# A change to a kernel

A Trainium2 kernel in raw Bass. Each change is traced through the code before it is run; then its result is given, and at the end why.

## The inputs

From the reference program:

~~~python
kernel_name = 'mk_macaron_d1_jaxref_r8_b701f2'
~~~

The reference program's inputs, by name, type and shape:

~~~text
L0_attn_x: float32 [16, 256, 128]
L0_attn_Wq: float32 [128, 512]
L0_attn_Wkv: float32 [128, 128]
L0_attn_Wo: float32 [512, 128]
L0_attn_norm_w: float32 [128]
L0_attn_norm_b: float32 [128]
L0_attn_out_norm_w: float32 [128]
L0_attn_out_norm_b: float32 [128]
L0_ffn_norm1_w: float32 [128]
L0_ffn_norm2_w: float32 [128]
L0_ffn_Wq: float32 [128, 128]
L0_ffn_Wdkv: float32 [64, 128]
L0_ffn_Wuk: float32 [128, 64]
L0_ffn_Wuv: float32 [128, 64]
L0_ffn_Wo: float32 [128, 128]
L0_ffn_ln_g: float32 [64]
L0_ffn_ln_b: float32 [64]
L0_ffn_gate_w: float32 [4, 128]
L0_ffn_gate_b: float32 [4]
L0_ffn_W1: float32 [4, 512, 128]
L0_ffn_b1: float32 [4, 512]
L0_ffn_W2: float32 [4, 128, 512]
L0_ffn_b2: float32 [4, 128]
~~~

## The kernel

This version passes the check below. Parts that the changes do not touch are left out, as marked.

~~~python
from contextlib import ExitStack
import concourse.bass as bass
import numpy as np
from concourse import mybir
F32 = mybir.dt.float32
F32R = mybir.dt.float32r
BF16 = mybir.dt.bfloat16
ALU = mybir.AluOpType
ACT = mybir.ActivationFunctionType
AX = mybir.AxisListType
P = 128
NB, SEQ, D = 16, 256, 128
NT = NB * SEQ // P
# ... lines 14 to 19 stand in the diff
AH, AD = 8, 64
EPS5, EPS6 = 1e-5, 1e-6
BIG = 1e30
GRP = 4
MSCALE = float(MD) ** -0.5
# ... lines 25 to 27 left out
def due(count):
    return max(count, 0) if is_int(count) else count
def value(eng, count):
    return due(count) if is_int(count) else eng.to_reg(count)
def cols(start, size):
    return slice(start, start + size) if is_int(start) else bass.ds(start, size)
def words(view):
    return view.bitcast(F32)
class Tiles:
    pass
def setup_phase(nc, T, A, sem):
    loaded = {name: sem(f"load_{name}") for name in ("x", "small", "w1", "w2")}
    step = sem("setup_step")
    zeroed = sem("setup_zeroed")
    tiles = ExitStack()
    def own(name, shape, dt=F32):
# ... lines 44 to 47 left out
    rows = own("rows", [GR, 2 + 2 * NE])
# ... lines 49 to 51 left out
    small = [
        (T.norm1, A["norm1"]), (T.wdkv, A["wdkv"]), (T.wq, A["wq"]), (T.wq_swap, A["wq_swap"]),
        (T.ln_g, A["ln_g"]), (T.ln_b, A["ln_b"]), (T.wuk, A["wuk"]), (T.wuk_swap, A["wuk_swap"]),
        (T.wuv, A["wuv"]), (T.wo, A["wo"]), (T.cos, A["cos"]), (T.sin, A["sin"]),
        (T.norm2, A["norm2"]), (T.gate, A["gate"]), (T.gate_b, A["gate_b"].to_broadcast([P, NE])),
        (rows, A["gate_sel"]),
        (T.awq, A["awq"]), (T.awk, A["awk"]), (T.awv, A["awv"]), (T.awo, A["awo"]),
# ... lines 59 to 64 stand in the diff
        def _(sp):
            sp.dma_start(T.X[:, :].rearrange("p (t d) -> p t d", d=D),
                         A["x"].rearrange("b (k p) d -> p (b k) d", p=P)).then_inc(loaded["x"], 16)
            sp.dma_start(w1[:, :], A["w1"]).then_inc(loaded["w1"], 16)
            sp.dma_start(w2[:, :], A["w2"]).then_inc(loaded["w2"], 16)
            sp.wait_ge(loaded["x"], 16)
# ... lines 71 to 78 left out
        def _(pool):
# ... lines 80 to 82 left out
            pool.memset(T.neg[:, :, :], 0.0).then_inc(zeroed, 1)
            pool.wait_ge(zeroed, 1)
            for m in (T.ident, T.ident_bf):
                pool.affine_select(out=m[:, :], in_=m[:, :], compare_op=ALU.not_equal, fill=1.0, base=0,
# ... lines 87 to 113 stand in the diff
            dve.tensor_copy(T.b2_rows[:, :], part[:, HID:HID + D])
# ... lines 115 to 130 stand in the diff
        self.bn = sem("mla_bn")
        self.stats = sem("mla_stats")
        self.veps = sem("mla_veps")
        self.rnorm = sem("mla_rnorm")
        self.u = sem("mla_u")
        self.turn = {k: sem(f"mla_{k}_ready") for k, _ in MISC_TURNS}
        self.taken = {k: sem(f"mla_{k}_taken") for k, _ in MISC_TURNS}
# ... lines 138 to 141 left out
        self.latn = sem("mla_latn")
        self.rot = sem("mla_rot")
# ... lines 144 to 150 stand in the diff
        self.mx_done = [sem(f"mla_mx_done{v}") for v in range(MX_BANKS)]
        self.st_full = [sem(f"mla_st_full{s}") for s in range(ST_BANKS)]
        self.exp = [sem(f"mla_exp{s}") for s in range(ST_BANKS)]
# ... lines 154 to 157 left out
def mla_phase(nc, T, S, base):
    tiles = ExitStack()
    with tiles:
        def sb(name, shape, dt=F32):
            return tiles.enter_context(nc.sbuf_tensor(f"mla{base}_{name}", shape, dt))
# ... lines 163 to 175 left out
        latn = sb("latn", [P, KT, LAT])
        latT = sb("latT", [LAT, SEQ])
# ... lines 178 to 185 stand in the diff
        mt_lo = sb("mt_lo", [MH, SEQ], F32R)
        pr = sb("pr", [P, RING, 512])
        ot = sb("ot", [P, 2, GRP, SEQ])
# ... lines 189 to 205 stand in the diff
            here = [(k, i + o) for k, o in MISC_TURNS if ok(i + o)]
            at = [k for k, _ in here].index(kind)
            if at:
                return here[at - 1]
            if is_int(i):
                old = [(k, i - 1 + o) for k, o in MISC_TURNS if ok(i - 1 + o)]
                return old[-1] if old else None
            return MISC_TURNS[-1][0], i + (MISC_TURNS[-1][1] - 1)
        first = 3 if base == 0 else 1
        def run(eng, iteration):
            for i in range(-3, first):
                iteration(i, i % 2)
            pairs = (NB - 3 - first) // 2
            with eng.Fori(0, pairs) as j:
                iteration(j * 2 + first, 1)
                iteration(j * 2 + (first + 1), 0)
            for i in range(2 * pairs + first, NB + 1):
# ... lines 223 to 245 stand in the diff
            def scale_factors(b):
                count0 = value(pool, n(b))
                count1 = value(pool, n(b - 1))
# ... lines 249 to 252 left out
                pool.tensor_scalar(veps[:, 1, :], mv[:, :, 1], 1.0 + EPS6, EPS5 * EPS6,
                                   ALU.mult, ALU.add).then_inc(S.veps, 1)
                pool.wait_ge(S.veps, due(n(b)))
                pool.tensor_tensor(rs[:, :, :], veps[:, :, :], T.neghalf[:, :, 0:KT], ALU.pow).then_inc(S.rnorm, 1)
            def latent_factors(b):
                count0 = value(pool, n(b))
                count1 = value(pool, n(b - 1))
                pool.wait_ge(T.made, 1)
                pool.wait_ge(S.lat_stats, count0)
                pool.wait_ge(S.latn, count1)
# ... lines 263 to 278 stand in the diff
                pool.wait_ge(T.made, 1)
                pool.wait_ge(S.exp[s % ST_BANKS], count0)
# ... lines 281 to 284 left out
                ins = pool.affine_select(out=view, in_=view, compare_op=ALU.is_ge, fill=0.0, base=0,
                                         pattern=[[0, view.shape[1]], [1, P]], channel_multiplier=-1)
                if s % 3 == 2:
                    ins.then_inc(S.masked[s // 3], 1)
            def iteration(i, par):
# ... lines 290 to 302 stand in the diff
        def _(act):
            def copy_out(kind, b, dst, src, func=ACT.Copy, **kw):
                act.wait_ge(S.turn[kind], due(n(b)))
                act.activation(dst, src, func, **kw).then_inc(S.taken[kind], 1)
            def exponentials(b, s):
                act.wait_ge(S.st_full[s % ST_BANKS], due(nu(b, s, ST_BANKS)))
                if s >= RING:
                    act.wait_ge(S.ov_full[(s - RING) // 3], due(n(b)))
# ... lines 311 to 322 stand in the diff
                        act.wait_ge(S.turn["q"], due(n(i + 1)))
                        copy_out("un_t", i + 2, unT[:, :], misc[:, 0:SEQ], scale=T.norm1[:, 0:1])
                    if s == 2 and ok(i - 1):
                        take_products(i - 1, 3, 1 - par)
                    if s == 4 and ok(i + 2):
                        act.wait_ge(S.turn["v"], due(n(i + 1)))
                        copy_out("latent_t", i + 2, latT[:, :], misc[0:LAT, 0:SEQ], ACT.Identity,
# ... lines 330 to 351 stand in the diff
        @block.vector
        def _(dve):
            def row_stats(b):
                for k in range(KT):
                    ins = dve.bn_stats(st6[:, k, :], X[:, cols(b * SEQ + k * D, D)])
                ins.then_inc(S.bn, 1)
                count0 = value(dve, n(b))
                dve.wait_ge(T.made, 1)
                dve.wait_ge(S.bn, count0)
                for k in range(KT):
                    ins = dve.bn_aggr(mv[:, k, :], st6[:, k, :])
                ins.then_inc(S.stats, 1)
            def norm_rows(b):
                dve.wait_ge(S.rnorm, due(n(b)))
                dve.wait_ge(S.turn["un_t"], due(n(b - 1)))
                for k in range(KT):
                    at = cols(b * SEQ + k * D, D)
                    dve.tensor_scalar(U[:, at], X[:, at], mv[:, k, 0:1], rs[:, 0, k:k + 1],
                                      ALU.subtract, ALU.mult)
                    ins = dve.tensor_scalar(un[:, k, :], X[:, at], mv[:, k, 0:1], rs[:, 1, k:k + 1],
                                            ALU.subtract, ALU.mult)
                ins.then_inc(S.u, 1)
            def latent_stats(b):
                dve.wait_ge(S.turn["latent"], due(n(b)))
                dve.tensor_copy(lat[:, :, :], misc[:, 0:KT * LAT].rearrange("p (k c) -> p k c", k=KT))\
                    .then_inc(S.taken["latent"], 1)
                dve.wait_ge(S.taken["latent"], due(n(b)))
# ... lines 379 to 387 left out
            def norm_latents(b):
                dve.wait_ge(S.lat_rnorm, due(n(b)))
                dve.wait_ge(S.turn["latent_t"], due(n(b - 1)))
                for k in range(KT):
                    ins = dve.tensor_scalar(latn[:, k, :], lat[:, k, :], lmv[:, k, 0:1], lrs[:, k:k + 1],
                                            ALU.subtract, ALU.mult)
# ... lines 394 to 400 stand in the diff
            def place_values(b, buf):
                dve.wait_ge(S.taken["v"], due(n(b)))
                dve.wait_ge(S.ov_full[GRP - 1], due(n(b - 2)))
                dve.tensor_copy(va[buf][:, :, :, 0:MD], vst[:, :, :, :]).then_inc(S.va, 1)
            def norm_heads(b, k):
                kind = f"head_t{k}"
                heads = misc[:, :].rearrange("p (h c) -> p h c", c=MW)
                dve.wait_ge(S.turn[kind], due(n(b)))
                dve.reciprocal(rec[:, k, :], heads[:, :, MD]).then_inc(S.recip[k], 1)
                dve.wait_ge(S.recip[k], due(n(b)))
                dve.wait_ge(S.turn["out_t"], due(n(b - 1)))
                dve.tensor_tensor(on[:, k, :, :], heads[:, :, 0:MD],
                                  rec[:, k, :].unsqueeze(2).to_broadcast([P, MH, MD]), ALU.mult)\
                    .then_inc(S.taken[kind], 1)
            def maxima(b, v):
# ... lines 416 to 458 stand in the diff
            def turn(kind, b, buf):
                if kind == "un_t":
                    pe.wait_ge(S.u, due(n(b)))
                    for k in range(KT):
                        ins = pe.transpose(misc[:, k * P:(k + 1) * P], un[:, k, :], T.ident[:, :])
                elif kind == "latent":
                    pe.wait_ge(S.taken["un_t"], due(n(b)))
# ... lines 466 to 475 left out
                elif kind == "k":
                    pe.wait_ge(S.taken["latent_t"], due(n(b)))
# ... lines 478 to 491 left out
                elif kind == "out_t":
                    pe.wait_ge(S.taken["head_t0"], due(n(b)))
                    pe.wait_ge(S.taken["head_t1"], due(n(b)))
# ... lines 495 to 497 left out
                elif kind == "wo":
                    pe.wait_ge(S.taken["out_t"], due(n(b)))
# ... lines 500 to 502 left out
                else:
                    pe.wait_ge(S.mx_done[(SLOTS - 1) % MX_BANKS], due(nu(b, SLOTS - 1, MX_BANKS)))
                    for k in range(KT):
                        ins = pe.transpose(misc[0:MH, k * P:(k + 1) * P], mx[:, k, :], T.ident[:, :])
# ... lines 507 to 513 stand in the diff
                heads = [4 * g + 2 * part, 4 * g + 2 * part + 1] if part < 2 else [4 * g + m for m in range(4)]
                t0 = 0 if part < 2 else P
# ... lines 516 to 537 stand in the diff
            def value_products(b, g, buf):
                if g == 0:
                    pe.wait_ge(S.va, due(n(b)))
# ... lines 541 to 545 left out
                for kt in range(KT):
                    for m in range(GRP):
                        h = 4 * g + m
                        s = 3 * g + (m // 2 if kt == 0 else 2)
                        size = SEQ - kt * P
                        at = (m % 2 if kt == 0 else m) * size
                        ins = pe.matmul(ov[g % 2][MW * m:MW * (m + 1), kt * P:SEQ], va[buf][:, kt, h, :],
                                        pr[:, s % RING, at:at + size], start=(kt == 0), stop=(kt == KT - 1),
                                        skip_group_check=True)
# ... lines 555 to 562 stand in the diff
                            free = value(pe, n(prev[1])) if prev else None
                            if kind == "latent_t":
                                pe.wait_ge(T.made, 1)
                            if prev:
                                pe.wait_ge(S.taken[prev[0]], free)
# ... lines 568 to 577 stand in the diff
                        if ok(i + off):
                            value_products(i + off, g, (par + off) % 2)
            run(pe, iteration)
CT = 4
CN = CT * P
NC = NT // CT
# ... lines 584 to 587 left out
GR = 3 * NE
class MoeSems:
    def __init__(self, sem):
# ... lines 591 to 598 left out
        self.xt = sem("moe_xt")
# ... lines 600 to 615 left out
def moe_phase(nc, T, S, base, out=None):
    tiles = ExitStack()
    with tiles:
        def sb(name, shape, dt=F32):
            return tiles.enter_context(nc.sbuf_tensor(f"moe{base}_{name}", shape, dt))
# ... lines 621 to 645 left out
        X, U = T.X, T.U
        def ok(c):
            return not is_int(c) or 0 <= c < NC
        def n(c):
            return c + (base + 1)
        def m(c, q):
            return (c + base) * (NQ // HR) + (q // HR + 1)
        def run(eng, iteration):
            first = 3 if base == 0 else 1
# ... lines 655 to 663 left out
        def _(sp):
            if out is None:
                return
            rows = out.rearrange("(c b) (k p) d -> c p (b k) d", p=P, b=NB // NC)
            for c in range(NC):
                sp.wait_ge(S.x, n(c))
                sp.dma_start(rows[c], X[:, c * CN:(c + 1) * CN].rearrange("p (t d) -> p t d", d=D))\
                    .then_inc(S.stored, 16)
            sp.wait_ge(S.stored, 16 * NC)
# ... lines 673 to 717 left out
        def _(dve):
# ... lines 719 to 740 left out
            def choose(c):
                def step(k):
# ... lines 743 to 752 left out
                dve.wait_ge(S.pick, step(3))
                dve.tensor_copy(seen[:, :, 1], eq[:, :, 0]).then_inc(S.pick, 1)
                for e in (1, 2):
                    dve.wait_ge(S.pick, step(3 + e))
                    dve.tensor_tensor(seen[:, :, e + 1], seen[:, :, e], eq[:, :, e], ALU.max)\
                        .then_inc(S.pick, 1)
                dve.wait_ge(S.pick, step(6))
# ... lines 760 to 763 left out
            def finish(c):
                dve.wait_ge(S.yt_ready, due(n(c)))
                at = cols(c * CN, CN)
                dve.tensor_tensor(total[:, :], yt[:, :], U[:, at], ALU.add).then_inc(S.sum, 1)
# ... lines 768 to 791 left out
        def _(pe):
# ... lines 793 to 816 left out
            def iteration(i, par):
                for q in range(NQ):
# ... lines 819 to 838 left out
                    if q == 8 and ok(i + 1):
                        c = i + 1
                        pe.wait_ge(S.xt, due(n(c)))
# ... lines 842 to 853 left out
PR4 = 4
PAIRS = AH // 2
# ... lines 856 to 863 stand in the diff
        self.stats = sem("mqa_stats")
        self.sum_eps = sem("mqa_sum_eps")
# ... lines 866 to 868 left out
        self.turn = {k: sem(f"mqa_{k}_ready") for k, _ in MISC_ORDER}
        self.taken = {k: sem(f"mqa_{k}_taken") for k, _ in MISC_ORDER}
# ... lines 871 to 876 left out
        self.mx = [sem(f"mqa_mx{n}") for n in range(2)]
# ... lines 878 to 892 left out
def mqa_phase(nc, T, S):
    tiles = ExitStack()
    with tiles:
        def sb(name, shape, dt=F32):
            return tiles.enter_context(nc.sbuf_tensor(f"mqa_{name}", shape, dt))
# ... lines 898 to 927 left out
        qp = [pb(f"q{n}") for n in range(2)]
        misc = pb("misc")
        block = tiles.enter_context(nc.Block("mqa"))
        X = T.X
        def ok(b):
            return not is_int(b) or 0 <= b < NB
        def n(b):
            return b + 1
        def nh(b, h):
# ... lines 937 to 941 left out
        def before(i, kind):
            here = [(k, i + o) for k, o in MISC_ORDER if ok(i + o)]
            at = [k for k, _ in here].index(kind)
# ... lines 945 to 950 left out
        def run(eng, iteration):
            first = 3
# ... lines 953 to 960 left out
        def take(eng, copy, b, h):
            eng.wait_ge(S.pt_full[h % 2], due(nh(b, h)))
            if h >= PR4:
                eng.wait_ge(S.ov_full[(h - PR4) // 2 % 2], due(np_(b, (h - PR4) // 2)))
            else:
                eng.wait_ge(S.ov_full[(h + AH - PR4) // 2 % 2], due(np_(b - 1, (h + AH - PR4) // 2)))
            copy(pt[:, h % PR4, :, :].rearrange("p t q -> p (t q)"), ptp[:, :]).then_inc(S.pt_sb[h % 2], 1)
        @block.gpsimd
        def _(pool):
# ... lines 970 to 988 left out
            def finish(b):
                pool.wait_ge(S.o_norm, due(n(b)))
                row = lambda t: t[:, :].unsqueeze(1).to_broadcast([P, KT, D])
# ... lines 992 to 995 left out
                at = cols(b * SEQ, SEQ)
# ... lines 997 to 1016 left out
        def _(act):
# ... lines 1018 to 1040 left out
            def iteration(i, par):
                for s in range(AH):
# ... lines 1043 to 1069 left out
                    if s in PAIR_SLOTS:
                        off, p = PAIR_SLOTS[s]
# ... lines 1072 to 1075 left out
        def _(dve):
            def row_stats(b):
                for k in range(KT):
                    ins = dve.bn_stats(st6[:, k, :], X[:, cols(b * SEQ + k * D, D)])
                ins.then_inc(S.bn, 1)
                count0 = value(dve, n(b))
                dve.wait_ge(T.made, 1)
                dve.wait_ge(S.bn, count0)
                for k in range(KT):
                    ins = dve.bn_aggr(mv[:, k, :], st6[:, k, :])
                ins.then_inc(S.stats, 1)
            def norm_rows(b):
                dve.wait_ge(S.rnorm, due(n(b)))
                dve.wait_ge(S.turn["xt"], due(n(b - 1)))
                for k in range(KT):
                    ins = dve.tensor_scalar(xn[:, k, :], X[:, cols(b * SEQ + k * D, D)], mv[:, k, 0:1],
                                            rs[:, k:k + 1], ALU.subtract, ALU.mult)
                ins.then_inc(S.xn, 1)
# ... lines 1094 to 1108 left out
            def out_rows(b):
                dve.wait_ge(S.turn["wo"], due(n(b)))
                dve.tensor_copy(o_sb[:, :, :].rearrange("p k d -> p (k d)"), misc[:, 0:KT * D])\
                    .then_inc(S.taken["wo"], 1)
                dve.wait_ge(S.taken["wo"], due(n(b)))
# ... lines 1114 to 1129 left out
            def iteration(i, par):
                for s in range(AH):
                    if ok(i):
                        maximum(i, s)
                    if s == 3 and ok(i + 1):
# ... lines 1135 to 1137 left out
                        dve.scalar_tensor_tensor(k_lo[buf][:, :], misc[:, 0:SEQ], ASCALE,
                                                 k_hi[buf][:, :].bitcast(F32), op0=ALU.mult, op1=ALU.subtract)\
                            .then_inc(S.taken["kv"], 1)
# ... lines 1141 to 1160 left out
        def _(pe):
            def scores(b, h, buf):
                s = h % 2
                pe.wait_ge(S.q, due(nq(b, h // 2)))
                if h == 0:
                    pe.wait_ge(S.taken["kv"], due(n(b)))
                pe.wait_ge(S.exp[s], due(nh(b, h) - 1))
                for t in range(KT):
# ... lines 1169 to 1171 left out
                    ins = pe.matmul(out, q, k_hi[buf][:, :], start=False, stop=(t == KT - 1),
                                    skip_group_check=True)
                ins.then_inc(S.s_full[s], 1)
            def transposes(b, h):
                s = h % 2
                pe.wait_ge(S.pn[s], due(nh(b, h)))
                pe.wait_ge(S.pt_sb[1 - s], due(nh(b, h - 1) if h else nh(b - 1, AH - 1)))
                for kt in range(KT):
                    for t in range(KT):
                        at = kt * SEQ + t * P
# ... lines 1182 to 1184 left out
            def value_products(b, p, buf):
                for s in range(2):
                    pe.wait_ge(S.pt_sb[s], due(nh(b, 2 * p + s)))
                pe.wait_ge(S.ov_sb[p % 2], due(np_(b, p) - 1))
                for kt in range(KT):
                    for m in range(2):
                        ins = pe.matmul(ovp[p % 2][AD * m:AD * (m + 1), 0:SEQ], vals[buf][:, kt, :],
                                        pt[:, (2 * p + m) % PR4, kt, :], start=(kt == 0), stop=(kt == KT - 1),
                                        skip_group_check=True)
                ins.then_inc(S.ov_full[p % 2], 1)
            def turn(kind, b):
# ... lines 1196 to 1204 left out
                else:
                    for r in range(2):
                        pe.wait_ge(S.ov_sb[r], due(np_(b, PAIRS - 2 + r)))
                    for k in range(KT):
                        for p in range(PAIRS):
                            ins = pe.matmul(misc[:, k * D:(k + 1) * D], oT[:, p, k * P:(k + 1) * P],
                                            T.awo[:, p * D:(p + 1) * D], start=(p == 0), stop=(p == PAIRS - 1))
                return ins
            def iteration(i, par):
# ... lines 1214 to 1221 stand in the diff
                                pe.wait_ge(S.taken[prev[0]], due(n(prev[1])))
                            turn(kind, i + off).then_inc(S.turn[kind], 1)
                    if s in Q_SLOTS and ok(i + 1):
                        b, p = i + 1, Q_SLOTS[s]
                        pe.wait_ge(S.taken["xt"], due(n(b)))
# ... lines 1227 to 1237 left out
                    if s in PAIR_SLOTS:
                        off, p = PAIR_SLOTS[s]
# ... lines 1240 to 1242 left out
def rotary_tables():
    half = MD // 2
    inv_freq = (np.float32(1.0) / np.float32(10000.0) ** (np.arange(half, dtype=np.float32) / np.float32(half)))
    angle = np.arange(SEQ, dtype=np.float32)[:, None] * inv_freq[None, :].astype(np.float32)
# ... lines 1247 to 1259 stand in the diff
        for e in range(NE):
            row = out[part * NE + e]
            row[0] = -1.0 if part > 0 else 0.0
            row[1] = -1.0 if part > 1 else 0.0
# ... lines 1264 to 1291 left out
def build(nc, A, out):
    ctx = ExitStack()
    with ctx:
        def sb(name, shape, dt=F32):
            return ctx.enter_context(nc.sbuf_tensor(name, shape, dt))
        def sem(name):
            return ctx.enter_context(nc.semaphore(name))
        T = Tiles()
        T.made = sem("made")
        T.X = sb("X", [P, NT * D])
        T.U = sb("U", [P, NT * D])
        T.wq, T.wq_swap = sb("wq", [D, P]), sb("wq_swap", [D, P])
        T.wuk, T.wuk_swap = sb("wuk", [LAT, P]), sb("wuk_swap", [LAT, P])
# ... lines 1305 to 1312 stand in the diff
        T.w2_hi, T.w2_lo = sb("w2_hi", [P, NQ * D], F32R), sb("w2_lo", [P, NQ * D], F32R)
        T.gate_rows, T.b2_rows = sb("gate_rows", [GR, NQ * P], BF16), sb("b2_rows", [GR, D], BF16)
        T.awq, T.awk, T.awv = sb("awq", [D, AH * P]), sb("awk", [D, P]), sb("awv", [D, AD])
        T.awo = sb("awo", [P, PAIRS * D])
        T.norm_w, T.norm_b = sb("norm_w", [D, 1]), sb("norm_b", [D, 1])
        T.out_w, T.out_b = sb("out_w", [P, D]), sb("out_b", [P, D])
        T.neghalf = sb("neghalf", [P, 2, KT])
        T.ident, T.ident_bf = sb("ident", [P, P]), sb("ident_bf", [P, P], BF16)
        T.neg = sb("neg", [P, 4, P], BF16)
# ... lines 1322 to 1339 left out
~~~

## The check

Each version is built for the chip and then run in the instruction-level simulator with its race detector on. The run must end, and the outputs must be finite and agree with the reference within bounds. A version can fail by a data race, a semaphore race, a deadlock, NaN or inf, wrong values, a read of memory that it has not written, or a refusal by the build. The simulator fills memory that was never written with NaN and refuses most reads of bytes that still belong to an earlier tile. The race detector takes semaphore waits and drains, with what follows from them, as order. Queue order serves between TensorE's matmuls and transposes, except in the row-tile case below; on another engine it does not order a compute instruction's write after an earlier compute instruction's read, whatever the distance. It also counts as data races, when nothing orders them, two engines on one PSUM bank and 32-partition quadrant, reads included; two matmuls from different row tiles of one tiling mode into one bank and quadrant; and two Pool instructions in which different Q7 cores both read or both write the same 16 partitions, the cores being counted from each operand's start partition. A wait on an engine's compute instruction covers its earlier compute instructions. Most reads of SBUF or PSUM bytes last written under another tensor's name are refused, padding included.

## Change 1, to the kernel above

~~~diff
--- before.py
+++ after.py
@@ -14,6 +14,7 @@
 KT = SEQ // P
 MH, MD = 16, 8
 MW = 32
+HH = MH // 2
 LAT = 64
 NE, HID = 4, 512
 HC = HID // P
@@ -59,6 +60,9 @@
         (T.norm_w, A["norm_w"]), (T.norm_b, A["norm_b"]),
         (T.out_w, A["out_w"].to_broadcast([P, D])), (T.out_b, A["out_b"].to_broadcast([P, D])),
     ]
+    def ones_under_keys(eng, buf):
+        rows = T.stack[buf][4 * MD:4 * MD + 2, :].bitcast(F32).rearrange("p (h c) -> p h c", h=MH)
+        eng.memset(rows[:, :, SEQ:2 * SEQ], 1.0)
     small_count = 16 * (len(small) + 6)
     with tiles, nc.Block("setup") as block:
         @block.sync
@@ -87,27 +91,27 @@
                                    pattern=[[-1, P]], channel_multiplier=1)
             pool.affine_select(out=T.neg[:, :, :], in_=T.neg[:, :, :], compare_op=ALU.is_ge, fill=-BIG, base=0,
                                pattern=[[0, 4], [-1, P]], channel_multiplier=1).then_inc(T.made, 1)
-            for buf in range(2):
-                pool.memset(T.kstack[buf][:, :].bitcast(F32), 0.0).then_inc(zeroed, 1)
-            pool.wait_ge(zeroed, 3)
-            for buf in range(2):
-                pool.memset(T.kstack[buf][4 * MD:4 * MD + 2, :].bitcast(F32), 1.0)
+            pool.memset(T.stack[1][:, :].bitcast(F32), 0.0).then_inc(zeroed, 1)
+            pool.wait_ge(zeroed, 2)
+            ones_under_keys(pool, 1)
         @block.vector
         def _(dve):
+            dve.memset(T.stack[0][:, :].bitcast(F32), 0.0).then_inc(step, 1)
+            dve.wait_ge(step, 1)
+            ones_under_keys(dve, 0)
             for buf in range(2):
-                dve.memset(T.qstack[buf][:, :].bitcast(F32), 0.0)
                 dve.memset(T.va[buf][:, :, :, :], 1.0)
             dve.wait_ge(loaded["small"], small_count)
             dve.tensor_copy(near[:, :], bias[:, :]).then_inc(step, 1)
-            dve.wait_ge(step, 1)
+            dve.wait_ge(step, 2)
             dve.scalar_tensor_tensor(rest[:, :], near[:, :], rows[:, 0:1], bias[:, :], op0=ALU.mult, op1=ALU.add)\
                 .then_inc(step, 1)
-            dve.wait_ge(step, 2)
+            dve.wait_ge(step, 3)
             dve.tensor_copy(near[:, :], rest[:, :]).then_inc(step, 1)
-            dve.wait_ge(step, 3)
+            dve.wait_ge(step, 4)
             dve.scalar_tensor_tensor(part[:, :], near[:, :], rows[:, 1:2], rest[:, :], op0=ALU.mult, op1=ALU.add)\
                 .then_inc(step, 1)
-            dve.wait_ge(step, 4)
+            dve.wait_ge(step, 5)
             for e in range(NE):
                 dve.tensor_scalar(T.gate_rows[:, e * HID:(e + 1) * HID], part[:, 0:HID],
                                   rows[:, 2 + e:3 + e], rows[:, 2 + NE + e:3 + NE + e], ALU.mult, ALU.add)
@@ -115,16 +119,19 @@
             for k, (name, w, hi, lo) in enumerate((("w1", w1, T.w1_hi, T.w1_lo), ("w2", w2, T.w2_hi, T.w2_lo))):
                 dve.wait_ge(loaded[name], 16)
                 dve.tensor_copy(hi[:, :], w[:, :]).then_inc(step, 1)
-                dve.wait_ge(step, 5 + k)
+                dve.wait_ge(step, 6 + k)
                 dve.tensor_tensor(lo[:, :], w[:, :], hi[:, :].bitcast(F32), ALU.subtract)
-MISC_TURNS = [("un_t", 2), ("latent", 2), ("q", 2), ("head_t0", -1), ("latent_t", 2), ("k", 2), ("v", 2),
-              ("head_t1", -1), ("out_t", -1), ("wo", -1), ("max_t", 1)]
-MAX_UNITS = {3: (0, 1), 4: (2, 3), 5: (4, 5), 6: (6, 7), 7: (8, 9), 8: (10, 11)}
+LATENT_MISC = {0: ("un_t", 2), 1: ("latent", 2), 2: ("q", 2), 3: ("head_t0", -1), 4: ("latent_t", 2), 5: ("k", 2),
+              6: ("head_t1", -1), 7: ("out_t", -1), 8: ("max_t", 1), 9: ("v", 2), 11: ("wo", -1)}
+MISC_TURNS = [LATENT_MISC[s] for s in sorted(LATENT_MISC)]
+UNITS = [unit for half in range(2) for unit in
+         [(half * HH + 4 * m, 4, 0) for m in range(2)] + [(half * HH + 2 * m, 2, 1) for m in range(4)]]
+MAX_SLOTS = {0: (0, 1), 1: (2,), 2: (3, 4), 3: (5,), 4: (6, 7), 5: (8, 9), 6: (10,), 7: (11,)}
 VALUE_SLOTS = {1: (-1, 3), 4: (0, 0), 7: (0, 1), 10: (0, 2)}
 SLOTS = 12
 MX_BANKS, ST_BANKS = 2, 3
 RING = 6
-STACK_DMAS = 9 * 16
+STACK_DMAS = 5 * 16
 MAXROW_DMAS = 2 * 16
 class MlaSems:
     def __init__(self, sem):
@@ -144,7 +151,7 @@
         self.hi = sem("mla_hi")
         self.lo = sem("mla_lo")
         self.va = sem("mla_va")
-        self.stack = sem("mla_stack")
+        self.stack = [sem(f"mla_stack{n}") for n in range(2)]
         self.maxrow = sem("mla_maxrow")
         self.mt_hi = sem("mla_mt_hi")
         self.mx_full = [sem(f"mla_mx_full{v}") for v in range(MX_BANKS)]
@@ -178,8 +185,8 @@
         t_cos = sb("t_cos", [P, 2, SEQ])
         t_sin = sb("t_sin", [P, 2, SEQ])
         rot = sb("rot", [P, 2, SEQ])
-        hi = sb("hi", [P, 2, SEQ], F32R)
-        lo = sb("lo", [P, 2, SEQ], F32R)
+        parts = sb("parts", [P, 4, SEQ], F32R)
+        hi, lo = parts[:, 0:3:2, :], parts[:, 1:4:2, :]
         vst = sb("vst", [P, KT, MH, MD])
         mx = sb("mx", [P, KT, MH])
         mt_hi = sb("mt_hi", [MH, SEQ], F32R)
@@ -189,17 +196,25 @@
         rec = sb("rec", [P, KT, MH])
         on = sb("on", [P, KT, MH, MD])
         onT = sb("onT", [D, SEQ])
-        qs, ks, va = T.qstack, T.kstack, T.va
+        va = T.va
         st = [pb(f"st{n}") for n in range(3)]
         mxp = [pb(f"mxp{n}") for n in range(2)]
         ov = [pb(f"ov{n}") for n in range(2)]
         misc = pb("misc")
         block = tiles.enter_context(nc.Block(f"mla{base}"))
         X, U = T.X, T.U
+        def queries(buf, h, first=0, size=SEQ):
+            return T.stack[buf][:, h * 2 * SEQ + first:h * 2 * SEQ + first + size]
+        def keys(buf, h, first=0, size=SEQ):
+            return T.stack[buf][:, (h * 2 + 1) * SEQ + first:(h * 2 + 1) * SEQ + first + size]
+        def query_rows(buf, row, rows, h, heads):
+            return words(T.stack[buf][row:row + rows, :].rearrange("p (h c) -> p h c", h=MH)[:, h:h + heads, 0:SEQ])
         def ok(b):
             return not is_int(b) or 0 <= b < NB
         def n(b):
             return b + (base + 1)
+        def nr(b, which):
+            return (b + base) * 2 + (which + 1)
         def nu(b, unit, banks):
             return (b + base) * (SLOTS // banks) + (unit // banks + 1)
         def before(i, kind):
@@ -223,23 +238,26 @@
                 iteration(i, i % 2)
         @block.sync
         def _(sp):
+            def stack(b, half, buf):
+                last = (SLOTS // 2) * (half + 1) - 1
+                read = value(sp, nu(b - 2, last, ST_BANKS))
+                passed = value(sp, nu(b - 1, half * SLOTS // 2, MX_BANKS))
+                split = value(sp, nr(b, 1))
+                sp.wait_ge(S.st_full[last % ST_BANKS], read)
+                sp.wait_ge(S.mx_full[0], passed)
+                sp.dma_start(query_rows(buf, 4 * MD, 2, half * HH, HH), query_rows(buf, 4 * MD + 2, 2, half * HH, HH))\
+                    .then_inc(S.stack[half], 16)
+                rows = slice(half * HH * MD, (half + 1) * HH * MD)
+                at = slice(half * HH * 2 * SEQ, (half + 1) * HH * 2 * SEQ)
+                for r, (q, k) in enumerate(((0, 2), (1, 2), (0, 3), (1, 3))):
+                    if r < 2:
+                        sp.wait_ge((S.hi, S.lo)[r], split)
+                    sp.dma_start(words(T.stack[buf][r * MD:(r + 1) * MD, at]), words(parts[rows, q:k + 1:k - q, :]))\
+                        .then_inc(S.stack[half], 16)
             def iteration(i, par):
-                if ok(i + 1):
-                    b, buf = i + 1, 1 - par
-                    sp.wait_ge(S.mt_hi, due(n(b)))
-                    sp.wait_ge(S.taken["max_t"], due(n(b)))
-                    sp.dma_start(words(qs[buf][4 * MD:4 * MD + 1, :]), words(mt_hi[:, :])).then_inc(S.maxrow, 16)
-                    sp.dma_start(words(qs[buf][4 * MD + 1:4 * MD + 2, :]), words(mt_lo[:, :])).then_inc(S.maxrow, 16)
                 if ok(i + 2):
-                    b, buf = i + 2, par
-                    sp.wait_ge(S.hi, due(n(b)))
-                    sp.wait_ge(S.lo, due(n(b)))
-                    sp.wait_ge(S.st_full[(SLOTS - 1) % ST_BANKS], due(nu(b - 2, SLOTS - 1, ST_BANKS)))
-                    for r, (qp, kp) in enumerate(((hi, hi), (lo, hi), (hi, lo), (lo, lo))):
-                        sp.dma_start(words(qs[buf][r * MD:(r + 1) * MD, :]), words(qp[:, 0, :])).then_inc(S.stack, 16)
-                        sp.dma_start(words(ks[buf][r * MD:(r + 1) * MD, :]), words(kp[:, 1, :])).then_inc(S.stack, 16)
-                    sp.dma_start(words(qs[buf][4 * MD:4 * MD + 2, :]), words(ks[buf][4 * MD + 2:4 * MD + 4, :]))\
-                        .then_inc(S.stack, 16)
+                    for half in range(2):
+                        stack(i + 2, half, par)
             run(sp, iteration)
         @block.gpsimd
         def _(pool):
@@ -263,16 +281,17 @@
                 pool.tensor_scalar(lveps[:, :], lmv[:, :, 1], EPS5, None, ALU.add).then_inc(S.lat_veps, 1)
                 pool.wait_ge(S.lat_veps, due(n(b)))
                 pool.tensor_tensor(lrs[:, :], lveps[:, :], T.neghalf[:, 0, 0:KT], ALU.pow).then_inc(S.lat_rnorm, 1)
-            def rotate(b):
-                pool.wait_ge(S.taken["q"], due(n(b)))
-                pool.wait_ge(S.taken["k"], due(n(b)))
-                pool.wait_ge(S.hi, due(n(b - 1)))
-                pool.wait_ge(S.lo, due(n(b - 1)))
-                pool.tensor_tensor(rot[:, :, :], t_cos[:, :, :], t_sin[:, :, :], ALU.add).then_inc(S.rot, 1)
-            def lower(b):
-                pool.wait_ge(S.hi, due(n(b)))
-                pool.wait_ge(S.stack, due(n(b - 1) * STACK_DMAS))
-                pool.tensor_tensor(lo[:, :, :], rot[:, :, :], hi[:, :, :].bitcast(F32),
+            def rotate(b, which):
+                pool.wait_ge(S.taken["qk"[which]], due(n(b)))
+                pool.wait_ge(S.hi, due(nr(b - 1, which)))
+                pool.wait_ge(S.lo, due(nr(b - 1, which)))
+                pool.tensor_tensor(rot[:, which, :], t_cos[:, which, :], t_sin[:, which, :], ALU.add)\
+                    .then_inc(S.rot, 1)
+            def lower(b, which):
+                pool.wait_ge(S.hi, due(nr(b, which)))
+                for half in range(2):
+                    pool.wait_ge(S.stack[half], due(n(b - 1) * STACK_DMAS))
+                pool.tensor_tensor(lo[:, which, :], rot[:, which, :], hi[:, which, :].bitcast(F32),
                                    ALU.subtract).then_inc(S.lo, 1)
             def causal(b, s):
                 count0 = value(pool, nu(b, s, ST_BANKS))
@@ -290,13 +309,13 @@
                 for s in range(SLOTS):
                     if ok(i):
                         causal(i, s)
-                    if s == 2 and ok(i + 2):
+                    if s == 1 and ok(i + 2):
                         latent_factors(i + 2)
-                    if s == 6 and ok(i + 2):
-                        rotate(i + 2)
-                    if s == 8 and ok(i + 2):
-                        lower(i + 2)
-                    if s == 10 and ok(i + 3):
+                    if s in (2, 5) and ok(i + 2):
+                        rotate(i + 2, (2, 5).index(s))
+                    if s in (4, 6) and ok(i + 2):
+                        lower(i + 2, (4, 6).index(s))
+                    if s == 8 and ok(i + 3):
                         scale_factors(i + 3)
             run(pool, iteration)
         @block.scalar
@@ -311,12 +330,21 @@
                 else:
                     act.wait_ge(S.ov_full[(s + SLOTS - RING) // 3], due(n(b - 1)))
                 act.activation(pr[:, s % RING, :], st[s % 3][:, :], ACT.Exp, scale=MSCALE).then_inc(S.exp[s % ST_BANKS], 1)
+            def upper(b, which):
+                act.wait_ge(S.rot, due(nr(b, which)))
+                for half in range(2):
+                    act.wait_ge(S.stack[half], due(n(b - 1) * STACK_DMAS))
+                act.activation(hi[:, which, :], rot[:, which, :], ACT.Copy).then_inc(S.hi, 1)
             def take_products(b, g, par):
                 act.wait_ge(S.ov_full[g], due(n(b)))
                 act.wait_ge(S.turn["head_t1"], due(n(b - 1) if g == GRP - 1 else n(b - 2)))
                 act.activation(ot[:, par, g, :], ov[g % 2][:, 0:SEQ], ACT.Copy).then_inc(S.ov_taken[g], 1)
             def iteration(i, par):
                 for s in range(SLOTS):
+                    if s == 8 and ok(i + 1):
+                        act.wait_ge(S.turn["max_t"], due(n(i + 1)))
+                        act.wait_ge(S.maxrow, due(n(i) * MAXROW_DMAS))
+                        act.activation(mt_hi[:, :], misc[0:MH, 0:SEQ], ACT.Copy).then_inc(S.mt_hi, 1)
                     if ok(i):
                         exponentials(i, s)
                     if s == 0 and ok(i + 2):
@@ -330,22 +358,21 @@
                                  scale=T.ln_g[:, 0:1], bias=T.ln_b[:, 0:1])
                     if s == 5 and ok(i):
                         take_products(i, 0, par)
-                    if s == 6 and ok(i + 2):
+                    if s == 7 and ok(i - 1):
+                        act.wait_ge(S.turn["wo"], due(n(i - 2)))
+                        copy_out("out_t", i - 1, onT[:, :], misc[:, 0:SEQ])
+                    if s in (3, 6) and ok(i + 2):
+                        upper(i + 2, (3, 6).index(s))
+                    if s == 9 and ok(i + 1):
+                        b, buf = i + 1, 1 - par
+                        act.wait_ge(S.taken["max_t"], due(n(b)))
+                        act.dma_start(query_rows(buf, 4 * MD, 1, 0, MH), words(mt_hi[:, :])).then_inc(S.maxrow, 16)
+                        act.dma_start(query_rows(buf, 4 * MD + 1, 1, 0, MH), words(mt_lo[:, :])).then_inc(S.maxrow, 16)
+                    if s == 9 and ok(i + 2):
                         act.wait_ge(S.va, due(n(i + 1)))
                         copy_out("v", i + 2, vst[:, :, :, :].rearrange("p k h d -> p (k h d)"), misc[:, 0:SEQ])
-                    if s == 7 and ok(i + 2):
-                        act.wait_ge(S.rot, due(n(i + 2)))
-                        act.wait_ge(S.stack, due(n(i + 1) * STACK_DMAS))
-                        act.activation(hi[:, :, :], rot[:, :, :], ACT.Copy).then_inc(S.hi, 1)
                     if s == 8 and ok(i):
                         take_products(i, 1, par)
-                    if s == 8 and ok(i - 1):
-                        act.wait_ge(S.turn["wo"], due(n(i - 2)))
-                        copy_out("out_t", i - 1, onT[:, :], misc[:, 0:SEQ])
-                    if s == 10 and ok(i + 1):
-                        act.wait_ge(S.turn["max_t"], due(n(i + 1)))
-                        act.wait_ge(S.maxrow, due(n(i) * MAXROW_DMAS))
-                        act.activation(mt_hi[:, :], misc[0:MH, 0:SEQ], ACT.Copy).then_inc(S.mt_hi, 1)
                     if s == 11 and ok(i):
                         take_products(i, 2, par)
             run(act, iteration)
@@ -394,7 +421,7 @@
                 ins.then_inc(S.latn, 1)
             def rotary_products(kind, which, b):
                 dve.wait_ge(S.turn[kind], due(n(b)))
-                dve.wait_ge(S.rot, due(n(b - 1)))
+                dve.wait_ge(S.rot, due(nr(b - 1, which)))
                 dve.tensor_tensor(t_cos[:, which, :], misc[:, 0:SEQ], T.cos[:, :], ALU.mult)
                 dve.tensor_tensor(t_sin[:, which, :], misc[:, SEQ:2 * SEQ], T.sin[:, :], ALU.mult)\
                     .then_inc(S.taken[kind], 1)
@@ -416,43 +443,43 @@
                 dve.wait_ge(S.mx_full[v % MX_BANKS], due(nu(b, v, MX_BANKS)))
                 if v == 0:
                     dve.wait_ge(S.turn["max_t"], due(n(b - 1)))
-                nh = 4 if v < 4 else 2
-                out = mx[:, 0, 4 * v:4 * v + 4] if v < 4 else mx[:, 1, 2 * (v - 4):2 * (v - 4) + 2]
-                dve.tensor_reduce(out, mxp[v % 2][:, :].rearrange("p (h k) -> p h k", h=nh), AX.X, ALU.max,
+                h, nh, t = UNITS[v]
+                dve.tensor_reduce(mx[:, t, h:h + nh], mxp[v % 2][:, :].rearrange("p (h k) -> p h k", h=nh), AX.X, ALU.max,
                                   negate=True).then_inc(S.mx_done[v % MX_BANKS], 1)
             def iteration(i, par):
                 for s in range(SLOTS):
+                    if s == 0 and ok(i + 3):
+                        row_stats(i + 3)
                     if s == 1 and ok(i + 2):
                         latent_stats(i + 2)
                     if s == 2 and ok(i + 2):
                         rotary_products("q", 0, i + 2)
-                        norm_latents(i + 2)
-                    if s == 2 and ok(i + 1):
+                    if s == 7 and ok(i + 1):
                         place_values(i + 1, 1 - par)
                     if s == 3 and ok(i - 1):
                         norm_heads(i - 1, 0)
+                    if s == 3 and ok(i + 2):
+                        norm_latents(i + 2)
                     if s == 5 and ok(i + 2):
                         rotary_products("k", 1, i + 2)
-                    if s == 7 and ok(i - 1):
+                    if s == 6 and ok(i - 1):
                         norm_heads(i - 1, 1)
-                    if s == 9 and ok(i - 1):
-                        b = i - 1
-                        dve.wait_ge(S.turn["wo"], due(n(b)))
-                        at = cols(b * SEQ, SEQ)
-                        dve.tensor_tensor(U[:, at], misc[:, 0:SEQ], U[:, at], ALU.add).then_inc(S.taken["wo"], 1)
-                    if s == 10 and ok(i + 1):
+                    if s == 8 and ok(i + 1):
                         b = i + 1
                         dve.wait_ge(S.mt_hi, due(n(b)))
                         dve.wait_ge(S.maxrow, due(n(b - 1) * MAXROW_DMAS))
                         dve.tensor_tensor(mt_lo[:, :], misc[0:MH, 0:SEQ], mt_hi[:, :].bitcast(F32),
                                           ALU.subtract).then_inc(S.taken["max_t"], 1)
+                    if s == 10 and ok(i + 3):
+                        norm_rows(i + 3)
+                    if s == 11 and ok(i - 1):
+                        b = i - 1
+                        dve.wait_ge(S.turn["wo"], due(n(b)))
+                        at = cols(b * SEQ, SEQ)
+                        dve.tensor_tensor(U[:, at], misc[:, 0:SEQ], U[:, at], ALU.add).then_inc(S.taken["wo"], 1)
                     if ok(i + 1):
-                        for v in MAX_UNITS.get(s, ()):
+                        for v in MAX_SLOTS.get(s, ()):
                             maxima(i + 1, v)
-                    if s == 9 and ok(i + 3):
-                        row_stats(i + 3)
-                    if s == 11 and ok(i + 3):
-                        norm_rows(i + 3)
             run(dve, iteration)
         @block.tensor
         def _(pe):
@@ -507,7 +534,8 @@
                 return ins
             def transposed_scores(b, s, buf):
                 if s == 0:
-                    pe.wait_ge(S.stack, due(n(b) * STACK_DMAS))
+                    for half in range(2):
+                        pe.wait_ge(S.stack[half], due(n(b) * STACK_DMAS))
                     pe.wait_ge(S.maxrow, due(n(b) * MAXROW_DMAS))
                 pe.wait_ge(S.exp[s % ST_BANKS], due(nu(b, s, ST_BANKS) - 1))
                 g, part = divmod(s, 3)
@@ -516,22 +544,19 @@
                 size = SEQ - t0
                 for m, h in enumerate(heads):
                     ins = pe.matmul(st[s % 3][:, m * size:(m + 1) * size],
-                                    ks[buf][:, h * SEQ + t0:h * SEQ + t0 + P],
-                                    qs[buf][:, h * SEQ + t0:(h + 1) * SEQ],
+                                    keys(buf, h, t0, P), queries(buf, h, t0, size),
                                     start=(m == 0), stop=(m == len(heads) - 1), skip_group_check=True)
                 ins.then_inc(S.st_full[s % ST_BANKS], 1)
             def plain_scores(b, v, buf):
-                if v == 0:
-                    pe.wait_ge(S.stack, due(n(b) * STACK_DMAS))
+                h, nh, t = UNITS[v]
+                if v % (SLOTS // 2) == 0:
+                    pe.wait_ge(S.stack[h // HH], due(n(b) * STACK_DMAS))
                 pe.wait_ge(S.mx_done[v % MX_BANKS], due(nu(b, v, MX_BANKS) - 1))
                 bank = mxp[v % 2]
-                t, heads = (0, range(4 * v, 4 * v + 4)) if v < 4 else (1, range(2 * v - 8, 2 * v - 6))
                 size = (t + 1) * P
-                for m, h in enumerate(heads):
-                    pe.matmul(bank[:, m * size:(m + 1) * size], qs[buf][:, h * SEQ + t * P:h * SEQ + (t + 1) * P],
-                              ks[buf][:, h * SEQ:h * SEQ + size], start=(m == 0), stop=False,
-                              skip_group_check=True)
-                nh = len(heads)
+                for m in range(nh):
+                    pe.matmul(bank[:, m * size:(m + 1) * size], queries(buf, h + m, t * P, P),
+                              keys(buf, h + m, 0, size), start=(m == 0), stop=False, skip_group_check=True)
                 pe.matmul(bank[:, :].rearrange("p (h k) -> p h k", h=nh)[:, :, size - P:size], T.ident_bf[:, :],
                           T.neg[:, 0:nh, :], start=False, stop=True, skip_group_check=True)\
                     .then_inc(S.mx_full[v % MX_BANKS], 1)
@@ -555,8 +580,10 @@
                 ins.then_inc(S.ov_full[g], 1)
             def iteration(i, par):
                 for s in range(SLOTS):
-                    if s < len(MISC_TURNS):
-                        kind, off = MISC_TURNS[s]
+                    if ok(i):
+                        transposed_scores(i, s, par)
+                    if s in LATENT_MISC:
+                        kind, off = LATENT_MISC[s]
                         if ok(i + off):
                             prev = before(i, kind)
                             turned = value(pe, n(i + off))
@@ -568,10 +595,8 @@
                             if kind == "latent_t":
                                 pe.wait_ge(S.latn, turned)
                             turn(kind, i + off, (par + off) % 2).then_inc(S.turn[kind], 1)
-                    if ok(i):
-                        transposed_scores(i, s, par)
                     if ok(i + 1):
-                        for v in MAX_UNITS.get(s, ()):
+                        for v in MAX_SLOTS.get(s, ()):
                             plain_scores(i + 1, v, 1 - par)
                     if s in VALUE_SLOTS:
                         off, g = VALUE_SLOTS[s]
@@ -856,8 +881,8 @@
 PT_LAG = 2
 Q_SLOTS = {3: 0, 5: 1, 6: 2, 7: 3}
 PAIR_SLOTS = {4: (0, 0), 6: (0, 1), 0: (-1, 2), 2: (-1, 3)}
-MISC_SLOTS = {0: ("xt", 1), 2: ("kv", 1), 4: ("wo", -1)}
-MISC_ORDER = [MISC_SLOTS[s] for s in sorted(MISC_SLOTS)]
+MULTI_MISC = {0: ("xt", 1), 2: ("kv", 1), 4: ("wo", -1)}
+MISC_ORDER = [MULTI_MISC[s] for s in sorted(MULTI_MISC)]
 class MqaSems:
     def __init__(self, sem):
         self.bn = sem("mqa_bn")
@@ -1214,8 +1239,8 @@
                 for s in range(AH):
                     if ok(i):
                         scores(i, s, par)
-                    if s in MISC_SLOTS:
-                        kind, off = MISC_SLOTS[s]
+                    if s in MULTI_MISC:
+                        kind, off = MULTI_MISC[s]
                         if ok(i + off):
                             prev = before(i, kind)
                             if prev:
@@ -1247,13 +1272,14 @@
     cos, sin = np.cos(angle).T, np.sin(angle).T
     cos8 = np.concatenate([cos, cos])
     sin8 = np.concatenate([-sin, sin])
-    return (np.ascontiguousarray(np.repeat(cos8, MH, axis=0), dtype=np.float32),
-            np.ascontiguousarray(np.repeat(sin8, MH, axis=0), dtype=np.float32))
+    rows = lambda a: np.ascontiguousarray(np.tile(np.repeat(a, HH, axis=0), (2, 1)), dtype=np.float32)
+    return rows(cos8), rows(sin8)
 def by_dim(w, swap=False):
     w = w.reshape(MH, MD, w.shape[1])
     if swap:
         w = np.concatenate([w[:, MD // 2:], w[:, :MD // 2]], axis=1)
-    return np.ascontiguousarray(w.transpose(2, 1, 0).reshape(w.shape[2], MH * MD))
+    w = w.reshape(2, HH, MD, w.shape[2])
+    return np.ascontiguousarray(w.transpose(3, 0, 2, 1).reshape(w.shape[3], MH * MD))
 def gate_rows_select():
     out = np.zeros((GR, 2 + 2 * NE), np.float32)
     for part in range(3):
@@ -1305,8 +1331,7 @@
         T.wuv, T.wo, T.wdkv = sb("wuv", [LAT, D]), sb("wo", [D, D]), sb("wdkv", [D, LAT])
         T.cos, T.sin = sb("cos", [P, SEQ]), sb("sin", [P, SEQ])
         T.norm1, T.ln_g, T.ln_b = sb("norm1", [D, 1]), sb("ln_g", [LAT, 1]), sb("ln_b", [LAT, 1])
-        T.qstack = [sb(f"qstack{n}", [P, MH * SEQ], F32R) for n in range(2)]
-        T.kstack = [sb(f"kstack{n}", [P, MH * SEQ], F32R) for n in range(2)]
+        T.stack = [sb(f"stack{n}", [P, MH * 2 * SEQ], F32R) for n in range(2)]
         T.va = [sb(f"va{n}", [P, KT, MH, MW]) for n in range(2)]
         T.norm2, T.gate, T.gate_b = sb("norm2", [D, 1]), sb("gate", [D, NE]), sb("gate_b", [P, NE])
         T.w1_hi, T.w1_lo = sb("w1_hi", [D, NQ * P], F32R), sb("w1_lo", [D, NQ * P], F32R)
~~~

### Trace

1. Hunks in order.
 - `HH = 8`; `ones_under_keys` sets partitions 32-33 of the key columns of `T.stack`.
 - Setup: Pool fills `stack[1]`, DVE fills `stack[0]`; `zeroed` and `step` counts shift.
 - `LATENT_MISC`, `UNITS` and `MAX_SLOTS` reorder the `misc` turns and maximum units; `STACK_DMAS = 80`; `S.stack` becomes two semaphores.
 - `parts` replaces `hi`/`lo`, which become strided views of it.
 - SP: `stack(b, half, buf)` writes one half; the max-row DMAs move to ACT.
 - Pool, ACT and DVE: rotate, upper and lower split by `which`; slots move.
 - PE: per-half waits, new operand slices, transposed scores ahead of the turns.
 - MQA rename; tables and `by_dim` reordered; `T.stack` replaces `qstack` and `kstack`.

2. Space. `T.stack` is 16*2*256*4 = 32 KiB per buffer, equal to a `qstack` plus a `kstack`. `parts` is 4 KiB, equal to `hi` plus `lo`. There is no growth.

3. Setup counts. Pool: the `neg` memset gives `zeroed` 1 and the `stack[1]` memset gives 2, so `pool.wait_ge(zeroed, 2)` precedes the ones. That wait also matters because the ones start at partition 32, so other Q7 cores serve them than served those partitions in the full memset. DVE: memset 1, `near` 2, `rest` 3, `near` 4, `part` 5, `hi` copies 6 and 7. The waits 1, 2, 3, 4, 5 and `6 + k` agree. All 128 rows of both buffers are written under the name `stack{n}` before any matmul.

4. Data layout. `by_dim` puts out columns (half, d, head in half), so a rotated row is half*64 + d*8 + hh. `np.tile(np.repeat(a, HH), (2, 1))` gives the tables the same order and 128 rows. For half 1 the source is `parts[64:128, q:k+1:k-q, :]`, [64, 2, 256] = 32768 elements; walked, it is d, hh, query/key, position. The destination is 8 partitions by columns 4096:8192, walked d, hh*512, query then key. The orders agree. The slices: 0:3:2 gives 0,2; 1:3:1 gives 1,2; 0:4:3 gives 0,3; 1:4:2 gives 1,3. With `hi` at 0,2 and `lo` at 1,3 these are the four hi/lo products. Shapes differ in rank across the DMA; nothing printed shows a rank check by the builder, and a stepped source slice leaves partitions in dim 0.

5. Do the score operands fit? `queries(buf, h, t*P, P)` starts at h*512 + t*128, and keys at h*512 + 256. `UNITS` gives, per half, two 4-head units for t = 0 and four 2-head units for t = 1: 512 columns each, 12 in all, and `MAX_SLOTS` names 0 to 11 once. `mx[:, t, h:h + nh]` keeps natural head order, which the max-row DMA to `query_rows(buf, 32, 1, 0, MH)` needs: 16 rows of 256.

6. Can a stack DMA overwrite columns still read? For b = 5, half 0: `last` = 5, so `st_full[2]` >= nu(3,5,3) = 3*4+2 = 14. Units 0 to 5 use heads 0-7, and TensorE matmuls complete in order. Half 1 waits for unit 11, 16. The plain scores of b = 3 were issued an iteration earlier on the same engine. For b = 0 the count is negative and `due` makes it 0.

7. Can increments of two batches mix on `S.stack[half]`? `stack(b, half)` waits `mx_full[0]` >= nu(b-1, 6*half, 2). Units 0 and 6 are even and belong to bank 0, and their matmuls follow `pe.wait_ge(S.stack[h // HH], ...)`. So all 80 of b-1 landed before the first DMA of b. Each half has 1 + 4 DMAs, matching `STACK_DMAS`.

8. Zeros against max rows. The zero copy of b reads rows 34-35, never written after setup. The max-row DMA of b-2 landed before transposed scores of b-2, which step 6 waits for. The max-row DMA of b follows `taken["max_t"]`, which follows all units of b and so both halves' DMAs. DVE waited `S.mt_hi` before that increment, so the ACT queue's DMA also has `mt_hi` complete. The next `mt_hi` write waits `S.maxrow` n(i)*32, so that semaphore does not mix either.

9. Split rotation. Increments run q then k on Pool and ACT, so nr = 2(b+base)+which+1 matches. For which = 1, b = 4, base 0: rotate waits hi and lo >= 8, protecting `rot[:, 1]`; upper waits rot >= 10 and both stacks of b = 3; lower waits hi >= 10 and both stacks. `hi` of b-1 was read by lower(b-1), covered through rotate's `S.lo` wait. SP waits hi, then lo, at nr(b,1), which covers both parts.

10. Moved DVE work: does a write meet an unordered earlier read? `row_stats` at s = 0 follows `norm_rows` of the previous iteration, which read `mv`. Its wait on `S.bn` covers those earlier DVE instructions before `bn_aggr`; Pool's read of `mv` is covered by the `rnorm` wait. `st6` is covered because `rnorm` follows Pool's scaling, which uses the aggregated `mv`. `place_values` at s = 7 waits `ov_full[3]` of i-1, made at PE slot 1, and ACT's next `vst` write waits `S.va`.

11. Turns. The order is un_t, latent, q, head_t0, latent_t, k, head_t1, out_t, max_t, v, wo; `before` derives from it, and the wrap gives wo of i-2. Wo waits `taken["out_t"]` explicitly as well as its predecessor v. For max_t, ACT and DVE both read `misc`, in order through `S.mt_hi`; v then waits DVE's `taken`.

12. Deadlock over a middle trip i = 5. Maximum unit 11 is at slot 7; max_t at PE slot 8 waits DVE slot 7. ACT takes `mt_hi` first in slot 8; PE's transposed score 8 needs only exponential 5, so nothing loops. DVE's `mt_lo` is slot 8, and ACT's DMAs and v copy are slot 9. Upper at 3 and 6 follows rotate at 2 and 5, and lower at 4 and 6 follows upper. `exponentials(9)` needs value products 1 at PE slot 7, which need masks 3-5 and `ov_taken[3]` of b-1, made at ACT slot 2. Plain unit 6 at slot 4 needs half 1 of b = 6, which waited `st_full` unit 11 of b = 4, past. `norm_rows` at 10 follows Pool's slot 8. No cycle appears.

13. Ends and second phase. At i = -2 stack(0) waits only on its own hi and lo; at i = 15 and 16 `ok` drops absent batches. With base = 16 the counts continue. Setup's ones under keys are never overwritten: DMAs write rows 0-31 and the query halves of 32-33.

14. Weighing. No fault was found. The riskiest new access is the early half-0 rewrite of a buffer whose other half is still being read; `sp.wait_ge(S.st_full[last % ST_BANKS], read)` closes it, with disjoint columns. What remains open is the builder's handling of the [8, 4096] from [64, 2, 256] DMA, and waits in left-out lines. The forecast is a pass.

Verdict before the run: it passes the check (chance of passing: 80 in 100).

### Result

The version failed with a data race.

~~~text
PsumBankConflict: PSUM bank conflict (core 0): PE WRITE(mla16_misc) and the earlier Activation READ(mla16_misc) both use PSUM bank 7, partitions 0-31, and nothing orders them: the earlier instruction is Activation instruction #1175 and engine PE is only synchronized with Activation instructions through #1172.
Prior Instruction I-10123 : ACT Activation wait:S[mla_v_ready]>=19 out=[dt.float32@mla16_vst_set:[[256, 128], [1, 256]]] in=[dt.float32@mla16_misc_set:[[512, 128], [1, 256]], 0, 1, 0] func=ActivationFunctionType.Copy  update:S[mla_v_taken]++1
Current Instruction I-11406 :  PE Matmult wait:S[mla_u]>=R[PE_tmp_11400] out=[dt.float32@mla16_misc_set:[[512, 128], [1, 128]]] in=[dt.float32@ident_set:[[128, 128], [1, 128]], dt.float32@mla16_un_set:[[256, 128], [1, 128]]] start_tensor_calc=True stop_tensor_calc=True is_transpose=True tile_size=(128, 128) tile_position=(0, 0) 
~~~

## Trying a fix

The message sets PE's `un_t` transpose, waiting on `mla_u` through a register, against ACT's `v` copy, `mla_v_ready` >= 19. With base 16 that copy is b = 2, made at i = 0; the register marks the loop, whose first trip is i = 1. There `before` returns its fixed wrap, now `wo` of i-2 = -1. The wait is `taken["wo"]` >= 16, already met by the first phase. At i = 0 `wo` is absent and `v` was the last turn, so nothing waits for its copy; the wait on exponential 9 of b = 0 stops just ahead of it. Ending `MISC_TURNS` with ("wo", -1) instead of ("max_t", 1) set this off. The loop must start where i-2 >= 0. `iteration(j * 2 + first, 1)` needs an odd start, so 3, as for base 0. MQA already has 3.

~~~diff
--- before.py
+++ after.py
@@ -227,5 +227,5 @@
                 return old[-1] if old else None
             return MISC_TURNS[-1][0], i + (MISC_TURNS[-1][1] - 1)
-        first = 3 if base == 0 else 1
+        first = 3
         def run(eng, iteration):
             for i in range(-3, first):
~~~

Trips 1 and 2 of the second phase become integers, so `before(1, "un_t")` gives `v` of b = 2 and `before(2, "un_t")` gives `wo` of b = 0. The loop then has 5 pairs, i = 3 to 12, and 13 to 16 follow, exactly as in the first phase, which ran past this point. No count or buffer changes; only the unrolled code grows. The remaining risk is a fault later in the second phase or in the values, which the stop hid. Chance of passing: 88 in 100.

The patched version passed the check.

The run confirms that starting the second phase's loop at i = 3 orders the pair and leaves nothing else for the check to report; the patched version was not run on a chip. It cures the fault and gives up one loop pair, unrolling i = 1 and 2. "The loop must start where i-2 >= 0" is too strong: with the start left at 1, the `un_t` turn could wait for `taken["v"]` of batch i + 1 as well as for `taken["wo"]`. The wait on `wo` must stay, because on later trips DVE's read of `misc` for `wo` comes after `v`.

## Why change 1 failed

The deciding rule is that the symbolic branch of `before` skips the `ok` filter which the integer branch applies, so the turn it names has to exist on the loop's first trip. Before the change the last turn was `("max_t", 1)`; batch 1 exists at i = 0, so `first` = 1 was sound.

On a chip nothing orders the pair either: a late copy could read overwritten values, and the Trainium skill's PSUM page says that simultaneous access raises an error rather than being arbitrated.

The trace in hindsight. Step 11 went wrong: "`before` derives from it, and the wrap gives wo of i-2." The wrap was computed, but it was assumed that this turn exists on the loop's first trip. Step 13 then let base 16 pass with "the counts continue" and tried no trip of that phase's loop.

The printed `first = 3 if base == 0 else 1`, put beside the symbolic return of `before`, was enough to show it. Step 12 took i = 5, a trip on which the fault cannot appear.

Step 14's "No fault was found" falls with these, and so do its choice of the half-0 rewrite as the riskiest access and its claim that only the builder's handling of a DMA and left-out waits remained open. The sums rechecked in steps 6 and 9 (14, 16, 8, 10) hold.

To carry over. When a change reorders a list whose last entry a symbolic loop body uses as the previous trip's turn, evaluate that entry on the first loop trip of each phase and check that the turn ran. A semaphore count carried over from an earlier phase can satisfy the wait for a turn that never happened.
